# A change to a kernel

A Trainium2 kernel in raw Bass. Each change is traced through the code before it is run; then its result is given, and at the end why.

## The inputs

The reference program's inputs, by name, type and shape:

~~~text
x: float32 [8, 256, 512]
ctx_2048: float32 [8, 256, 512]
L0_attn_Wq: float32 [2048, 512]
L0_attn_bq: float32 [2048]
L0_attn_Wk: float32 [512, 512]
L0_attn_bk: float32 [512]
L0_attn_Wv: float32 [512, 512]
L0_attn_bv: float32 [512]
L0_attn_Wo: float32 [512, 2048]
L0_xattn_ssm_kernel: float32 [32, 512]
L0_xattn_D: float32 [32]
L0_ffn_gate_w: float32 [1408, 512]
L0_ffn_up_w: float32 [1408, 512]
L0_ffn_down_w: float32 [512, 1408]
L0_ffn_gate_s: float32 [1408]
L0_ffn_up_s: float32 [1408]
L0_ffn_down_s: float32 [512]
L1_attn_Wqkv: float32 [512, 1536]
L1_attn_q_ln_scale: float32 [512]
L1_attn_k_ln_scale: float32 [512]
L1_attn_out_W: float32 [512, 512]
L1_xattn_gamma: float32 []
L1_ffn_Wr: float32 [512, 8]
L1_ffn_br: float32 [8]
L1_ffn_Wd: float32 [8, 512, 16]
L1_ffn_bd: float32 [8, 16]
L1_ffn_Wu: float32 [8, 16, 512]
L1_ffn_bu: float32 [8, 512]
~~~

## The kernel

This version passes the check below. Parts that the changes do not touch are left out, as marked.

~~~python
from contextlib import ExitStack
import concourse.bass as bass
from concourse import mybir
P = 128
B, S, D = 8, 256, 512
T = S // P
KT = D // P
EPS = 1e-5
RING = 3 * 2 * D
F32 = mybir.dt.float32
F32R = mybir.dt.float32r
ALU = mybir.AluOpType
# ... lines 13 to 17 left out
        self.sems = []
        self.x0 = ctx.enter_context(nc.sbuf_tensor("x0", [P, T, D], F32))
        self.ring = ctx.enter_context(nc.sbuf_tensor("ring", [P, RING], F32))
        self.ident = ctx.enter_context(nc.sbuf_tensor("ident", [P, P], F32))
# ... lines 22 to 24 left out
        self.sems.append(self.nc.alloc_semaphore(name=name))
        return self.sems[-1]
    def clear(self):
        self.nc.clear_and_free_semaphores(self.sems)
        self.nc.all_engine_barrier()
        self.sems = []
# ... lines 31 to 37 left out
def over_batches(eng, body, tail=None):
    for b in range(B):
        body(b, b % 2, b == 0, b == B - 1)
    if tail:
        tail(B, 0)
# ... lines 43 to 47 left out
    def __init__(self, core, name, ahead, parts):
        self.pieces = [(dram, hi, lo) for dram, (hi, lo) in zip(ahead.weights, parts, strict=True)]
        self.buf, self.depth, self.loaded = ahead.buf, ahead.depth, ahead.loaded
        self.hi_done = core.sem(f"{name}_hi_done")
        self.lo_done = core.sem(f"{name}_lo_done")
    def load(self, sp, start=0, end=None):
        for n in range(max(start, self.depth), end or len(self.pieces)):
            sp.wait_ge(self.lo_done, n - self.depth + 1)
            sp.dma_start(self.buf(n), self.pieces[n][0]).then_inc(self.loaded[n % self.depth], 16)
    def round_hi(self, act, start, end):
        for n in range(start, end):
            act.wait_ge(self.loaded[n % self.depth], 16 * (n // self.depth + 1))
            act.activation(self.pieces[n][1], self.buf(n), ACT.Copy).then_inc(self.hi_done, 1)
    def take_lo(self, dve, start, end):
        for n in range(start, end):
            dve.wait_ge(self.hi_done, n + 1)
            dve.tensor_tensor(self.pieces[n][2], self.buf(n), self.pieces[n][1], ALU.subtract).then_inc(self.lo_done, 1)
class Ahead:
    def __init__(self, core, name, src, weights=(), size=RING, depth=None):
        self.core, self.src, self.weights, self.size, self.depth = core, src, weights, size, depth or RING // size
        self.x_loaded = core.nc.alloc_semaphore(name=f"{name}_x_loaded0")
        self.loaded = [core.nc.alloc_semaphore(name=f"{name}_w_loaded{i}") for i in range(self.depth if weights else 0)]
# ... lines 70 to 83 left out
        self.core, self.src = core, src
        sb = lambda n, s, dt: ctx.enter_context(nc.sbuf_tensor(f"{name}_{n}", s, dt))
        self.x = [core.x0, sb("x1", [P, T, D], F32)]
        self.hi = [sb(f"xt_hi{u}", [P, KT, S], F32R) for u in range(2)]
        self.lo = [sb(f"xt_lo{u}", [P, KT, S], F32R) for u in range(2)]
        self.bank = ctx.enter_context(nc.psum_tensor(f"{name}_xt_psum", [P, 2, S], F32))
# ... lines 90 to 93 left out
    def load(self, sp, b, u):
        sp.dma_start(self.x[u][:], rows(self.src, b)).then_inc(self.loaded[u], 16)
    def wait_loaded(self, eng, b, u):
        eng.wait_ge(self.loaded[u], 16 * (b // 2) + 16 if ints(b) else 8 * (b - u) + 16)
    def turn(self, pe, b, u, halves=(0, 1)):
# ... lines 99 to 107 left out
    def round_hi(self, act, b, u, halves=(0, 1)):
        for r in halves:
            act.wait_ge(self.turned, 2 * b + r + 1)
            act.activation(self.hi[u][:, 2 * r:2 * r + 2, :], self.bank[:], ACT.Copy).then_inc(self.hi_done, 1)
    def take_lo(self, dve, b, u, halves=(0, 1)):
        for r in halves:
            dve.wait_ge(self.hi_done, 2 * b + r + 1)
            dve.tensor_tensor(self.lo[u][:, 2 * r:2 * r + 2, :], self.bank[:],
                              self.hi[u][:, 2 * r:2 * r + 2, :], ALU.subtract).then_inc(self.lo_done, 1)
# ... lines 117 to 121 left out
        self.core, self.dst = core, dst
        sb = lambda n, s: ctx.enter_context(nc.sbuf_tensor(f"{name}_{n}", s, F32))
# ... lines 124 to 134 left out
        self.stored = core.sem(f"{name}_stored")
# ... lines 136 to 143 left out
    def power(self, pool, b):
        pool.wait_ge(self.mv_done, T * b + T)
        wait_from(pool, self.y_done, T * b)
        pool.tensor_tensor(self.rstd[:], self.mv[:, :, 1], self.core.eps[:], ALU.add).then_inc(self.eps_added, 1)
        pool.wait_ge(self.eps_added, b + 1)
        pool.tensor_tensor(self.rstd[:], self.rstd[:], self.core.minus_half[:], ALU.pow).then_inc(self.rstd_done, 1)
# ... lines 150 to 157 left out
    def store(self, sp, b, row=None, r=None):
# ... lines 159 to 177 left out
H0, KVH, HD = 16, 4, 128
# ... lines 179 to 184 left out
def l0_keys_values(core, ahead, after, kv, x, bk, bv):
    nc = core.nc
    with ExitStack() as ctx:
        sb = lambda n, s, dt=F32: ctx.enter_context(nc.sbuf_tensor(n, s, dt))
        pb = lambda n, s: ctx.enter_context(nc.psum_tensor(n, s, F32))
        W = KVH * HD
        wk = [sb(f"wk_{x}", [P, KT, W], F32R) for x in ("hi", "lo")]
        wv = [sb(f"wv_{x}", [P, KT, W], F32R) for x in ("hi", "lo")]
        split = Split(core, "wkv", ahead, [(w[0][:, k:k + 2, :], w[1][:, k:k + 2, :]) for w in (wk, wv) for k in (0, 2)])
        xt = Transposed(core, ctx, "a1", x, ahead)
# ... lines 195 to 205 left out
        with nc.Block() as block:
# ... lines 207 to 268 left out
            def _(pe):
# ... lines 270 to 290 left out
                def body(b, u, first, last):
# ... lines 292 to 297 left out
                    if first:
                        pe.wait_ge(split.lo_done, len(split.pieces))
                    for t in range(T):
                        if not last:
# ... lines 302 to 314 stand in the diff
        xt = Transposed(core, ctx, "a2", x, ahead)
        norm = Norm(core, ctx, "n1", y)
        bq_col, bq1 = sb("bq_col", [P, H0]), sb("bq1", [P, H0])
        ex = [sb(f"ex{j}", [P, 2, S]) for j in range(2)]
# ... lines 319 to 326 stand in the diff
        q_mm, eq_done, mq_done, sq_done = (core.sem(n) for n in ("q_mm", "eq_done", "mq_done", "sq_done"))
        a_mm, dn_done, rn_done, at_done = (core.sem(n) for n in ("a_mm", "dn_done", "rn_done", "at_done"))
# ... lines 329 to 333 left out
        with nc.Block() as block:
            @block.sync
            def _(sp):
# ... lines 337 to 340 left out
                def body(b, u, first, last):
                    norm.store(sp, b)
                    if not last and not (ints(b) and b >= B - 2):
                        xt.load(sp, b + 2, u)
                for b in range(B - 1):
                    body(b, b % 2, b == 0, b == B - 2)
# ... lines 347 to 359 stand in the diff
                split.round_hi(act, 0, 2)
                def scale(b, p):
# ... lines 362 to 373 left out
                def body(b, u, first, last):
                    for p, attend, _ in steps(b, first):
# ... lines 376 to 379 left out
                        act.activation(ex[p % 2][:], ex[p % 2][:], ACT.Exp).then_inc(eq_done, 1)
                        if p in (4, 6) and not last:
# ... lines 382 to 391 stand in the diff
                dve.wait_ge(bq_loaded, 16)
                dve.tensor_scalar(bq1[:], bq_col[:], 1.0, None, ALU.add).then_inc(bq1_set, 1)
# ... lines 394 to 447 left out
            def _(pe):
# ... lines 449 to 490 left out
                def body(b, u, first, last):
                    xt.wait_ready(pe, b)
                    for p, now, before in steps(b, first):
# ... lines 494 to 500 left out
                        for c, r in now:
# ... lines 502 to 512 stand in the diff
NCOL = PAIRS * B
LB = D // P
HB = HI * B
PAD = P
WIN = 12 * B
# ... lines 518 to 525 stand in the diff
    nc = core.nc
    with nc.sbuf_tensor("kpad", [HC, PAD + D], F32) as kpad, nc.sbuf_tensor("dcol", [HC, 1], F32) as dcol:
        zeroed, loaded, added, stored = (core.sem(f"kpad_{n}") for n in ("zeroed", "loaded", "added", "stored"))
# ... lines 529 to 544 left out
def pair_rows(dram, p):
    return dram.rearrange("(b s) d -> s b d", b=B)[2 * HI * p:2 * HI * (p + 1)]
class MixerAhead(Ahead):
# ... lines 548 to 583 stand in the diff
        gu_ps = [pb(f"gu_ps{k}", [P, 2, S]) for k in range(2)]
        d_ps = [pb(f"d_ps{t}", [P, D]) for t in range(T)]
        xt_ps = pb("m_xt_ps", [P, 2, S])
# ... lines 587 to 598 stand in the diff
        gu_mm, sg_done, hm_done, hh_done, hl_done, d_mm, d_scaled, added = (s(n) for n in (
# ... lines 600 to 674 stand in the diff
                store(NB - 1)
                sp.wait_ge(stored[(NB - 1) % 3], 32 * ((NB - 1) // 3 + 1))
# ... lines 677 to 691 stand in the diff
                        pool.wait_ge(y2_done, p)
                    pool.tensor_tensor(rstd2[:], mv2[:, 1:2], core.eps[:, 0:1], ALU.add).then_inc(ve2_done, 1)
                    pool.wait_ge(ve2_done, p + 1)
                    pool.tensor_tensor(rstd2[:], rstd2[:], core.minus_half[:, 0:1], ALU.pow).then_inc(rstd2_done, 1)
                def block_power(m):
                    pool.wait_ge(mv3_done, T * m + T)
                    if m:
                        pool.wait_ge(y3_done, T * m)
# ... lines 700 to 710 stand in the diff
                        block_power(m - 1)
# ... lines 712 to 725 stand in the diff
                        if h >= 3:
                            act.wait_ge(pr_done, h - 2)
# ... lines 728 to 748 stand in the diff
                        if m:
                            act.wait_ge(gu_mm, NJ * m)
                        act.activation(xh[:, 2 * r:2 * r + 2, :], xt_ps[:], ACT.Copy).then_inc(xh_done, 1)
# ... lines 752 to 757 left out
                def round_h(m, j):
# ... lines 759 to 762 left out
                    act.activation(hh[n % 2][:], hm[:], ACT.Copy).then_inc(hh_done, 1)
                def conv(t):
# ... lines 765 to 781 stand in the diff
                        if t is not None:
# ... lines 783 to 786 left out
                    if t is not None and j != 0:
                        conv(t)
# ... lines 789 to 796 stand in the diff
                    dve.wait_ge(low_done, h + 1)
                    dve.tensor_tensor(around(y, 0, WIN, 5), around(y, 0, WIN, 5), around(q, 4 * B, B, 5), ALU.mult)\
# ... lines 799 to 805 stand in the diff
                    dve.wait_ge(fold_done, 3 * h + 1)
                    dve.tensor_tensor(around(y, WIN, WIN, 2), around(y, WIN, WIN, 2), around(y, 3 * WIN, WIN, 2), ALU.add)\
                       .then_inc(fold_done, 1)
                    dve.wait_ge(fold_done, 3 * h + 2)
                    dve.tensor_tensor(at(1), at(1), at(2), ALU.add).then_inc(fold_done, 1)
                    dve.wait_ge(fold_done, 3 * h + 3)
# ... lines 812 to 824 left out
                def pair_apply(p):
                    m, t = divmod(p, T)
                    r = xb[m % 3][:, t, :]
                    dve.wait_ge(rstd2_done, p + 1)
                    dve.tensor_scalar(r, r, mv2[:, 0:1], rstd2[:], ALU.subtract, ALU.mult).then_inc(y2_done, 1)
# ... lines 830 to 860 left out
                def apply(m):
                    dve.wait_ge(rstd3_done, m + 1)
                    r = xb[m % 3]
                    for t in range(T):
                        dve.tensor_scalar(r[:, t, :], r[:, t, :], mv3[:, t, 0:1], rstd3[:, t:t + 1],
                                          ALU.subtract, ALU.mult).then_inc(y3_done, 1)
                def conv(t):
                    if t % 2 and 3 <= t <= NU + 1:
# ... lines 869 to 881 stand in the diff
                        if m:
# ... lines 883 to 897 left out
            def _(pe):
                tr_free = []
                def turn(src, sem, freed):
                    if tr_free:
                        pe.wait_ge(*tr_free.pop())
                    for k in range(LB):
                        last = pe.transpose(tr[:, k, :], src[k], core.ident[:])
# ... lines 905 to 913 stand in the diff
                    turn([xb[m % 3][:, t, k * P:(k + 1) * P] for k in range(LB)], q_turned, (q_copied, p + 1))
                def turn_o(p):
# ... lines 916 to 933 stand in the diff
                    if t < NU:
                        unit(t)
# ... lines 936 to 963 left out
                def down(m, j):
                    n = NJ * m + j
                    if m == 0:
                        pe.wait_ge(split.lo_done, 3 * j + 3)
# ... lines 968 to 970 left out
                    for t in range(T):
                        ts = slice(t * P, (t + 1) * P)
# ... lines 973 to 979 stand in the diff
                        if m:
                            down(m - 1, NJ - 1)
# ... lines 982 to 994 left out
NG, GH = 4, 4
# ... lines 996 to 1003 left out
        sb = lambda n, s, dt=F32: ctx.enter_context(nc.sbuf_tensor(n, s, dt))
        pb = lambda n, s: ctx.enter_context(nc.psum_tensor(n, s, F32))
        w = [sb(f"wqkv_{x}", [P, KT, 3, D], F32R) for x in ("hi", "lo")]
        wo = [sb(f"wout_{x}", [P, KT, D], F32R) for x in ("hi", "lo")]
        split = Split(core, "wqkvo", ahead, [[part[:, k:k + 2, i, :] for part in w] for i in range(3) for k in (0, 2)]
                      + [[part[:, k:k + 2, :] for part in wo] for k in (0, 2)])
        norm = Norm(core, ctx, "n4", y)
        xb = [core.x0, sb("d_x1", [P, T, D])]
        xh = [sb(f"d_xt_hi{u}", [P, KT, S], F32R) for u in range(2)]
        xl = [sb(f"d_xt_lo{u}", [P, KT, S], F32R) for u in range(2)]
# ... lines 1014 to 1030 left out
        sums = [sb(f"sums{i}", [P, T, GH]) for i in range(2)]
# ... lines 1032 to 1046 left out
        x_loaded = [ahead.x_loaded, s("x_loaded1")]
# ... lines 1048 to 1050 left out
        rq_done, kn_done, q_turned, k_turned = s("rq_done"), s("kn_done"), s("q_turned"), s("k_turned")
        q_copied, k_copied = s("q_copied"), s("k_copied")
# ... lines 1053 to 1076 left out
                def load(b):
                    sp.dma_start(xb[b % 2][:], rows(x, b)).then_inc(x_loaded[b % 2], 16)
# ... lines 1079 to 1377 left out
                def turn_q(b, t, n=0):
                    in_spare(2 if b else t, n, q_copied, T * b + t + 1)
                    pe.wait_ge(p_free[unit_bank(b, 0, t)], unit_count(b, 0, t))
                    for g in range(NG):
                        last = pe.transpose(q_bank(b, t)[:, g, :], qn[t][:, g * P:(g + 1) * P], core.ident[:])
                    last.then_inc(q_turned, 1)
# ... lines 1384 to 1478 left out
HT = P // CX
XSCALE = CX ** -0.5
NQ = D // P
# ... lines 1482 to 1486 left out
        sb = lambda n, s, dt=F32: ctx.enter_context(nc.sbuf_tensor(n, s, dt))
        pb = lambda n, s: ctx.enter_context(nc.psum_tensor(n, s, F32))
        norm = Norm(core, ctx, "n5", y)
# ... lines 1490 to 1492 left out
        parts = {n: sb(f"e_{n}", [P, T, D], F32R) for n in ("xh", "xl", "ch", "cl")}
# ... lines 1494 to 1499 left out
        sums = [sb(f"e_sums{i}", [P, HT, NQ]) for i in range(2)]
# ... lines 1501 to 1509 left out
        x_loaded, c_loaded, g_loaded = [ahead.x_loaded, s("x1")], [ahead.loaded[0], s("c1")], s("g_loaded")
# ... lines 1511 to 1514 left out
        c_turned, m_read, s_mm, nb_done, e_done = (s(n) for n in (
            "c_turned", "m_read", "s_mm", "nb_done", "e_done"))
# ... lines 1517 to 1535 left out
        def take_lo(eng, b, u, n):
            hi, done, lo, src, mine = (("xh", xh_done, "xl", xs, xl_done) if n == "xl"
                                       else ("ch", ch_done, "cl", cs, cl_done))
            eng.wait_ge(done, b + 1)
            eng.tensor_tensor(parts[lo][:], src[u][:], parts[hi][:], ALU.subtract).then_inc(mine, 1)
# ... lines 1541 to 1544 left out
                def load(b, u):
                    sp.dma_start(xs[u][:], rows(x, b)).then_inc(x_loaded[u], 16)
                    sp.dma_start(cs[u][:], rows(ctx_in, b)).then_inc(c_loaded[u], 16)
# ... lines 1548 to 1609 left out
                def context(b, u, r):
                    act.wait_ge(c_turned, 2 * b + r + 1)
                    wait_from(act, v_mm, T * (b - 1))
                    act.activation(vt[u][:, 2 * r:2 * r + 2, :].rearrange("p k s -> p (k s)"), m_ps[:], ACT.Copy)\
                       .then_inc(m_read, 1)
# ... lines 1615 to 1792 left out
        sb = lambda n, s, dt=F32: ctx.enter_context(nc.sbuf_tensor(n, s, dt))
        pb = lambda n, s: ctx.enter_context(nc.psum_tensor(n, s, F32))
        norm = Norm(core, ctx, "n6", y)
# ... lines 1796 to 1819 left out
        x_loaded, xr_loaded = [ahead.x_loaded, s("x1")], [s("xr0"), s("xr1")]
# ... lines 1821 to 1830 left out
                def load(b, u):
                    sp.dma_start(xs[u][:], rows(x, b)).then_inc(x_loaded[u], 16)
# ... lines 1833 to 1882 left out
                def body(b, u, first, last):
                    if not last:
                        turned(b + 1, 1 - u)
                    if not first:
                        hidden(b - 1, 1 - u)
                    exponential(b)
# ... lines 1889 to 2020 left out
def decoder(nc, x, ctx, ctx_rev, wqT, bq, wkT, bk, wvT, bv, woT, ssm_kernel, d_skip, gateT, upT, downT, gate_s,
            up_s, down_s, wqkv, q_scale, k_scale, wout, gamma, wr, br, wdn, bd, wup, bu, out):
    with ExitStack() as stack:
        core = Core(nc, stack)
        between = [nc.dram_tensor(f"x_after_{i}", (B * S, D), F32, kind="Internal").ap() for i in range(1, 6)]
        padded = nc.dram_tensor("padded_kernels", (HC, PAD + D), F32, kind="Internal").ap()
        to_kv = Ahead(core, "a1", x, kv_weights(wkT, wvT), 2 * D)
        to_attention = Ahead(core, "a2", x, qo_weights(wqT, woT), 2 * D)
        to_mixer = MixerAhead(core, "b", ctx_rev, ffn_weights(gateT, upT, downT), D, 3)
        to_causal = Ahead(core, "d", between[2], qkvo_weights(wqkv, wout), 2 * D)
        to_cross = Ahead(core, "e", between[3], [rows(ctx, 0)], 2 * D)
# ... lines 2032 to 2042 stand in the diff
        l1_experts(core, to_experts, between[4], out, wr, br, wdn, bd, wup, bu)
def kernel(x, ctx_2048, L0_attn_Wq, L0_attn_bq, L0_attn_Wk, L0_attn_bk, L0_attn_Wv, L0_attn_bv, L0_attn_Wo,
# ... lines 2045 to 2056 left out
    context = tokens(ctx_2048)
# ... lines 2058 to 2073 left out
    args = [nc.dram_tensor(name, a.shape, mybir.dt.from_np(a.dtype), kind="ExternalInput").ap()
            for name, a in arrays.items()]
    args.append(nc.dram_tensor("out_x", (B * S, D), F32, kind="ExternalOutput").ap())
    decoder(nc, *args)
    return run(nc, [arrays], core_ids=[0]).results[0]["out_x"].reshape(B, S, D)
~~~

## The check

Each version is built for the chip and then run in the instruction-level simulator with its race detector on. The run must end, and the outputs must be finite and agree with the reference within bounds. A version can fail by a data race, a semaphore race, a deadlock, NaN or inf, wrong values, a read of memory that it has not written, or a refusal by the build. The simulator fills memory that was never written with NaN and refuses most reads of bytes that still belong to an earlier tile.

## Change 1, to the kernel above

~~~diff
--- before.py
+++ after.py
@@ -302,13 +302,13 @@
                             xt.turn(pe, b + 1, 1 - u, [t])
                         project(wv, v_ps, v_mm, v_done, b, u, [t])
                 over_batches(pe, body, lambda b, u: products(b - 1))
-def l0_attention(core, ahead, after, kv, x, y, bq):
+def l0_attention(core, ahead, after, kv, x, y, bq, first_heads):
     nc = core.nc
     NP = H0 // 2
     with ExitStack() as ctx:
         sb = lambda n, s, dt=F32: ctx.enter_context(nc.sbuf_tensor(n, s, dt))
         pb = lambda n, s: ctx.enter_context(nc.psum_tensor(n, s, F32))
-        wq = [sb(f"wq_{x}", [P, KT, H0 * HD], F32R) for x in ("hi", "lo")]
+        wq = first_heads.wq
         wo = [sb(f"wo_{x}", [P, H0, D], F32R) for x in ("hi", "lo")]
         split = Split(core, "wqo", ahead, [part for p in range(NP) for part in (
             [w[:, :, 2 * p * HD:(2 * p + 2) * HD] for w in wq], [w[:, 2 * p:2 * p + 2, :] for w in wo])])
@@ -319,8 +319,11 @@
         at = sb("at", [P, T, 2 * HD])
         rn = sb("rn", [P, T, 2])
         th, tl = sb("th", [P, 2, S], F32R), sb("tl", [P, 2, S], F32R)
-        q_ps = [pb(f"q_ps{j}", [P, 2, S]) for j in range(2)]
-        a_ps = [pb(f"a_ps{t}", [P, 2, 256]) for t in range(T)]
+        q_pair, a_pair = pb("q_ps", [P, 2, 2, S]), pb("a_ps", [P, T, 2, 256])
+        q_ps = [q_pair[:, j, :, :] for j in range(2)]
+        a_ps = [a_pair[:, t, :, :] for t in range(T)]
+        y_ps = [pair[:].rearrange("p j h n -> p j (h n)") for pair in (q_pair, a_pair)]
+        c_bank = xt.bank[:].rearrange("p k (t n) -> p (k t) n", t=T)
         t_ps = pb("t_ps", [P, 2, S])
         o_ps = [pb(f"o_ps{t}", [P, D]) for t in range(T)]
         bq_loaded, bq1_set = core.sem("bq_loaded"), core.sem("bq1_set")
@@ -347,13 +350,23 @@
                 sp.wait_ge(norm.stored, 16)
                 after.load_x(sp)
                 after.load_weights(sp)
+                sp.wait_ge(q_mm, NP * B)
+                first_heads.windows(sp, 0)
+                first_heads.windows(sp, 1)
+                first_heads.context(sp, 2)
                 body(B - 1, 1, False, True)
+                first_heads.windows(sp, 2)
                 sp.wait_ge(norm.stored, 16 * B)
+                first_heads.queries(sp, 0)
+                first_heads.queries(sp, 1)
+                first_heads.windows(sp, 3)
             @block.gpsimd
             def _(pool):
-                def body(b, u, first, last):
+                for b in range(B - 1):
                     norm.power(pool, b)
-                over_batches(pool, body)
+                for h in range(4):
+                    first_heads.products(pool, h)
+                norm.power(pool, B - 1)
             @block.scalar
             def _(act):
                 xt.round_hi(act, 0, 0)
@@ -382,10 +395,20 @@
                             xt.round_hi(act, b + 1, 1 - u, [p // 2 - 2])
                         for c, r in attend:
                             scale(c, r)
+                            if b == B - 1 and p == NP - 1:
+                                act.wait_ge(q_mm, NP * B)
+                                first_heads.copy_c(act, 0, c_bank)
                             round_t(c, r)
                 def tail(b, u):
                     scale(b - 1, NP - 1)
+                    for h in range(2):
+                        first_heads.squares(act, h)
                     round_t(b - 1, NP - 1)
+                    first_heads.copy_c(act, 1, c_bank)
+                    for h in range(2, 4):
+                        first_heads.squares(act, h)
+                    for t in range(4):
+                        first_heads.copy_y(act, t, y_ps[t % 2])
                 over_batches(act, body, tail)
             @block.vector
             def _(dve):
@@ -502,11 +525,19 @@
                             turn(c, r)
                         if p in (3, 5) and not last:
                             xt.turn(pe, b + 1, 1 - u, [(p - 3) // 2])
+                        if p == 5 and last:
+                            first_heads.turn_c(pe, 0, c_bank)
                 def tail(b, u):
                     attend(b - 1, NP - 1)
                     project_out(b - 1, NP - 2)
                     turn(b - 1, NP - 1)
+                    pe.wait_ge(first_heads.c_copied, 1)
+                    first_heads.turn_c(pe, 1, c_bank)
                     project_out(b - 1, NP - 1)
+                    for t in range(4):
+                        if t >= 2:
+                            pe.wait_ge(first_heads.ys_done, t - 1)
+                        first_heads.unit(pe, t, y_ps[t % 2])
                 over_batches(pe, body, tail)
 HC, HI = 32, 8
 PAIRS = HI * (HI + 1) // 2
@@ -518,8 +549,10 @@
 EXT = 3 * B
 XCOL = 4 * WIN + HB
 NU = 2 * HC
-UP = 13
+UP = 12
+UP_PIECES = 10
 SLOTS_WITH_UNIT = (0, 1, 3, 4, 5, 7, 8, 9)
+FIRST_SLOTS = (0, 1, 2, 3, 4, 5, 7, 8, 9)
 NB = HC // 4
 LAST_TICK = 4 * (HC // 2 - 1) + 8
 def pad_kernels(core, kernel, dskip, padded):
@@ -548,36 +581,143 @@
     def load_x(self, sp):
         for p in range(2):
             sp.dma_start(self.core.x0[:, p, :], pair_rows(self.src, p)).then_inc(self.x_loaded, 16)
+def around(tile, first, step, count):
+    whole = tile if len(tile.ap) == 3 else tile.rearrange("p k r n -> p k (r n)")
+    start = whole[:, :, first:first + 1]
+    return bass.AP(tensor=start.tensor, offset=start.offset,
+                   ap=[list(start.ap[0]), list(start.ap[1]), [step, count], [1, HB]])
+SHARED = 2 * 4 * KT * H0 * HD
+class Convolution:
+    def __init__(self, core, start, ahead, x, ctx_rev, padded):
+        self.core, self.ahead = core, ahead
+        self.x, self.ctx_rev, self.padded = x, ctx_rev, padded
+        place = [start]
+        def take(name, shape, dt=F32):
+            tile = core.nc.alloc_sbuf_tensor_at(name, shape, dt, offset=place[0])
+            size = 4
+            for n in shape[1:]:
+                size *= n
+            place[0] += size
+            return tile
+        self.wq = [take(f"wq_{i}", [P, KT, H0 * HD], F32R) for i in ("hi", "lo")]
+        assert place[0] == start + SHARED
+        place[0] = start
+        self.wd_lo = take("wd_lo", [P, NJ, D], F32R)
+        place[0] -= 2 * 4 * LB * XCOL
+        self.early = [take(f"ccy{k}", [P, LB, XCOL]) for k in (2, 3)]
+        self.steady = [take(f"ccy{k}", [P, LB, XCOL]) for k in range(2)]
+        self.ct = take("ct", [P, LB, 2, 2, HB])
+        self.toep = [take(f"toep{k}", [P, D]) for k in range(2)]
+        self.xb = [take(f"m_x{k}", [P, T, D]) for k in range(2)]
+        self.crow = take("c_row", [P, D])
+        self.qt = [take(f"qt{k}", [P, LB, 2, HB]) for k in range(2)]
+        self.ot = take("ot", [P, LB, P])
+        self.xh = take("m_xt_hi", [P, KT, S], F32R)
+        assert place[0] <= start + SHARED
+        self.sems = []
+        def s(n):
+            self.sems.append(core.nc.alloc_semaphore(name="m_" + n))
+            return self.sems[-1]
+        self.c_loaded, self.toep_loaded = s("c_loaded"), [s("toep_loaded0"), s("toep_loaded1")]
+        self.q_loaded = [[s(f"q_loaded{k}{t}") for t in range(T)] for k in range(3)]
+        self.c_turned, self.c_copied, self.cc_done, self.sq_done = s("c_turned"), s("c_copied"), s("cc_done"), s("sq_done")
+        self.conv_mm, self.ys_done, self.ot_done = s("conv_mm"), s("ys_done"), s("ot_done")
+        self.stored = [s(f"stored{k}") for k in range(3)]
+    def ccy(self, h):
+        return self.early[h % 2] if h in (2, 3) else self.steady[h % 2]
+    def wait_free(self, eng, h):
+        if h >= 4:
+            eng.wait_ge(self.ot_done, h - 3 if h < 6 else h - 1)
+    def windows(self, sp, h):
+        row = self.padded[h:h + 1, 1:1 + D]
+        if h >= 2:
+            sp.wait_ge(self.conv_mm, 2 * h - 2)
+        sp.dma_start(self.toep[h % 2][:], bass.AP(tensor=row.tensor, offset=row.offset, ap=[[1, P], [1, D]]))\
+          .then_inc(self.toep_loaded[h % 2], 16)
+    def queries(self, sp, p):
+        m, t = divmod(p, T)
+        if m >= 3:
+            sp.wait_ge(self.stored[m % 3], 32 * (m // 3))
+        elif m == 2:
+            sp.wait_ge(self.c_turned, 2)
+        xb = (self.xb + [self.core.x0])[m % 3]
+        sp.dma_start(xb[:, t, :], pair_rows(self.x, p)).then_inc(self.q_loaded[m % 3][t], 16)
+    def context(self, sp, p):
+        if p > 2:
+            sp.wait_ge(self.c_turned, p)
+        sp.dma_start(self.crow[:], pair_rows(self.ctx_rev, p)).then_inc(self.c_loaded, 16)
+    def products(self, pool, h):
+        p = h // 2
+        c, out = self.ct[:, :, h % 2, :, :], self.ccy(h)
+        self.wait_free(pool, h)
+        pool.wait_ge(self.c_copied, p + 1)
+        pool.tensor_tensor(out[:, :, 0:HB // 2], c[:, :, 0, 0:HB // 2], c[:, :, 0, HB // 2:HB], ALU.mult)
+        pool.tensor_tensor(out[:, :, HB // 2:HB // 2 + 3 * HB].rearrange("p k (r n) -> p k r n", r=3),
+                           around(c, 0, 0, 3), around(c, 5 * B, B, 3), ALU.mult).then_inc(self.cc_done, 1)
+    def copy_c(self, act, p, bank):
+        act.wait_ge(self.c_turned, p + 1)
+        if p:
+            act.wait_ge(self.cc_done, 2 * p)
+            act.wait_ge(self.sq_done, 2 * p)
+        act.activation(self.ct[:].rearrange("p k h r n -> p (k h) r n"),
+                       bank.rearrange("p k (h n) -> p (k h) n", h=2).unsqueeze(2).to_broadcast([P, 2 * LB, 2, HB]),
+                       ACT.Copy).then_inc(self.c_copied, 1)
+    def squares(self, act, h):
+        self.wait_free(act, h)
+        act.wait_ge(self.c_copied, h // 2 + 1)
+        act.activation(self.ccy(h)[:, :, NCOL - HB:NCOL], self.ct[:, :, h % 2, 0, :], ACT.Square).then_inc(self.sq_done, 1)
+    def copy_y(self, act, t, yp):
+        h, half = divmod(t, 2)
+        act.wait_ge(self.conv_mm, t + 1)
+        y = self.ccy(h)[:, 2 - 2 * half:4 - 2 * half, :]
+        slots = yp[:, :, HB // 2:NCOL].rearrange("p k (r n) -> p k r n", r=4)
+        act.activation(y[:, :, 0:HB].rearrange("p k (r n) -> p k r n", r=2),
+                       yp[:, :, 0:HB // 2].unsqueeze(2).to_broadcast([P, 2, 2, HB // 2]), ACT.Copy)
+        act.activation(around(y, WIN, WIN, 4), slots, ACT.Copy)
+        act.activation(around(y, WIN + HB, WIN, 3)[:, :, :, 0:EXT], slots[:, :, 0:3, 0:EXT], ACT.Copy)\
+           .then_inc(self.ys_done, 1)
+    def turn_c(self, pe, p, bank):
+        pe.wait_ge(*((self.ahead.x_loaded, 32) if p < 2 else (self.c_loaded, 16 * (p - 1))))
+        src = self.core.x0[:, p, :] if p < 2 else self.crow[:]
+        for k in range(LB):
+            last = pe.transpose(bank[:, k, :], src[:, k * P:(k + 1) * P], self.core.ident[:])
+        last.then_inc(self.c_turned, 1)
+    def unit(self, pe, t, yp):
+        h, half = divmod(t, 2)
+        if half == 0:
+            pe.wait_ge(self.cc_done, h + 1)
+            pe.wait_ge(self.sq_done, h + 1)
+            pe.wait_ge(self.toep_loaded[h % 2], 16 * (h // 2) + 16)
+        for lo in (2 - 2 * half, 3 - 2 * half):
+            for li in range(lo + 1):
+                last = pe.matmul(yp[:, lo % 2, 0:NCOL], self.toep[h % 2][:, (lo - li) * P:(lo - li + 1) * P],
+                                 self.ccy(h)[:, li, 0:NCOL], start=(li == 0), stop=(li == lo))
+        last.then_inc(self.conv_mm, 1)
 INTER = 1408
 NJ = INTER // P
 def ffn_weights(gateT, upT, downT):
     return [piece for j in range(NJ) for piece in (
         blocks_of(gateT, 0, KT, slice(j * P, (j + 1) * P)), blocks_of(upT, 0, KT, slice(j * P, (j + 1) * P)),
         blocks_of(downT, j, 1, slice(0, D)))]
-def l0_mixer(core, ahead, after, x, y, ctx_rev, padded, gs, us, ds):
+def l0_mixer(core, ahead, after, cv, x, y, gs, us, ds):
     nc = core.nc
     with ExitStack() as ctx:
         sb = lambda n, s, dt=F32: ctx.enter_context(nc.sbuf_tensor(n, s, dt))
         pb = lambda n, s: ctx.enter_context(nc.psum_tensor(n, s, F32))
         wg = [sb(f"wg_{x}", [P, KT, INTER], F32R) for x in ("hi", "lo")]
         wu = [sb(f"wu_{x}", [P, KT, INTER], F32R) for x in ("hi", "lo")]
-        wd = [sb(f"wd_{x}", [P, NJ, D], F32R) for x in ("hi", "lo")]
+        wd = [sb("wd_hi", [P, NJ, D], F32R), cv.wd_lo]
         split = Split(core, "wgud", ahead, [part for j in range(NJ) for part in (
             [w[:, :, j * P:(j + 1) * P] for w in wg], [w[:, :, j * P:(j + 1) * P] for w in wu],
             [w[:, j:j + 1, :] for w in wd])])
         gs_col, us_col, ds_row = sb("gs_col", [P, NJ]), sb("us_col", [P, NJ]), sb("ds_row", [P, D])
-        xb = [sb("m_x0", [P, T, D]), sb("m_x1", [P, T, D]), core.x0]
-        crow = sb("c_row", [P, D])
-        ct = sb("ct", [P, LB, 2, 2, HB])
-        qt = [sb("qt0", [P, LB, 2, HB]), sb("qt1", [P, LB, 2, HB]),
-              core.ring[:, 3 * D:4 * D].rearrange("p (k r n) -> p k r n", k=LB, r=2)]
-        toep = [sb(f"toep{k}", [P, D]) for k in range(2)]
-        ccy = [sb(f"ccy{k}", [P, LB, XCOL]) for k in range(2)]
+        xb = cv.xb + [core.x0]
+        qt = cv.qt + [core.ring[:, 3 * D:4 * D].rearrange("p (k r n) -> p k r n", k=LB, r=2)]
         low = core.ring[:, 4 * D:4 * D + LB * 3 * HB].rearrange("p (k r n) -> p k r n", k=LB, r=3)
-        ot = sb("ot", [P, LB, P])
+        ot, xh = cv.ot, cv.xh
         st2, mv2, rstd2 = sb("m_st2", [P, 6]), sb("m_mv2", [P, 2]), sb("m_rstd2", [P, 1])
         st3, mv3, rstd3 = sb("m_st3", [P, T, 6]), sb("m_mv3", [P, T, 2]), sb("m_rstd3", [P, T])
-        xh, xl = sb("m_xt_hi", [P, KT, S], F32R), sb("m_xt_lo", [P, KT, S], F32R)
+        xl = sb("m_xt_lo", [P, KT, S], F32R)
         sg, hm = sb("sg", [P, S]), sb("hm", [P, S])
         hh = [sb(f"hh{k}", [P, S], F32R) for k in range(2)]
         hl = [sb(f"hl{k}", [P, S], F32R) for k in range(2)]
@@ -587,12 +727,10 @@
         tr = pb("m_tr_ps", [P, LB, P])
         yp = pb("yp", [P, 2, 512])
         s = lambda n: core.sem("m_" + n)
-        c_loaded, q_loaded = s("c_loaded"), [[s(f"q_loaded{k}{t}") for t in range(T)] for k in range(3)]
-        toep_loaded, scales_loaded = [s("toep_loaded0"), s("toep_loaded1")], s("scales_loaded")
-        c_turned, q_turned, o_turned = s("c_turned"), s("q_turned"), s("o_turned")
-        c_copied, q_copied, o_added = s("c_copied"), s("q_copied"), s("o_added")
-        cc_done, sq_done, conv_mm, ys_done = s("cc_done"), s("sq_done"), s("conv_mm"), s("ys_done")
-        low_done, pr_done, fold_done, ot_done = s("low_done"), s("pr_done"), s("fold_done"), s("ot_done")
+        q_loaded, ot_done, stored = cv.q_loaded, cv.ot_done, cv.stored
+        scales_loaded = s("scales_loaded")
+        q_turned, o_turned, q_copied, o_added = s("q_turned"), s("o_turned"), s("q_copied"), s("o_added")
+        low_done, pr_done, fold_done = s("low_done"), s("pr_done"), s("fold_done")
         st2_done, mv2_done, ve2_done, rstd2_done, y2_done = (s(n) for n in (
             "st2_done", "mv2_done", "ve2_done", "rstd2_done", "y2_done"))
         x_turned, xh_done, xl_done = s("x_turned"), s("xh_done"), s("xl_done")
@@ -600,75 +738,58 @@
             "gu_mm", "sg_done", "hm_done", "hh_done", "hl_done", "d_mm", "d_scaled", "added"))
         st3_done, mv3_done, ve3_done, rstd3_done, y3_done = (s(n) for n in (
             "st3_done", "mv3_done", "ve3_done", "rstd3_done", "y3_done"))
-        stored = [s(f"stored{k}") for k in range(3)]
-        def around(tile, first, step, count):
-            whole = tile if len(tile.ap) == 3 else tile.rearrange("p k r n -> p k (r n)")
-            start = whole[:, :, first:first + 1]
-            return bass.AP(tensor=start.tensor, offset=start.offset,
-                           ap=[list(start.ap[0]), list(start.ap[1]), [step, count], [1, HB]])
         def schedule():
-            for t in range(UP):
-                yield None, None, t
             t = UP
             for m in range(NB):
                 for j in range(NJ):
-                    if j in SLOTS_WITH_UNIT and t <= LAST_TICK:
+                    if j in (FIRST_SLOTS if m == 0 else SLOTS_WITH_UNIT) and t <= LAST_TICK:
                         yield m, j, t
                         t += 1
                     else:
                         yield m, j, None
-        def pieces(m, j, t):
-            if m is None:
-                return range(t, t + 1)
-            return range(UP + 2 * j, min(UP + 2 * j + 2, len(split.pieces))) if m == 0 else range(0)
+        def pieces(m, j):
+            return range(UP_PIECES + 2 * j + (j > 6), UP_PIECES + 2 * j + 2 + (j >= 6)) if m == 0 else range(0)
         def heads_at(t):
             return (t + 1) // 2 if t % 2 and 3 <= t <= 2 * HC - 3 else None
         with nc.Block() as block:
             @block.sync
             def _(sp):
-                def windows(h):
-                    row = padded[h:h + 1, 1:1 + D]
-                    if h >= 2:
-                        sp.wait_ge(conv_mm, 2 * h - 2)
-                    sp.dma_start(toep[h % 2][:], bass.AP(tensor=row.tensor, offset=row.offset, ap=[[1, P], [1, D]]))\
-                      .then_inc(toep_loaded[h % 2], 16)
-                def queries(p):
-                    m, t = divmod(p, T)
-                    if m >= 3:
-                        sp.wait_ge(stored[m % 3], 32 * (m // 3))
-                    elif m == 2:
-                        sp.wait_ge(c_turned, 2)
-                    sp.dma_start(xb[m % 3][:, t, :], pair_rows(x, p)).then_inc(q_loaded[m % 3][t], 16)
-                def context(p):
-                    if p > 2:
-                        sp.wait_ge(c_turned, p)
-                    sp.dma_start(crow[:], pair_rows(ctx_rev, p)).then_inc(c_loaded, 16)
                 def store(m):
                     sp.wait_ge(y3_done, T * m + T)
                     for t in range(T):
                         sp.dma_start(pair_rows(y, T * m + t), xb[m % 3][:, t, :]).then_inc(stored[m % 3], 16)
-                windows(0)
-                windows(1)
-                for p in range(3):
-                    queries(p)
-                context(2)
+                def piece(n):
+                    if n + split.depth < len(split.pieces):
+                        split.load(sp, n + split.depth, n + split.depth + 1)
+                cv.queries(sp, 2)
+                cv.queries(sp, 3)
                 sp.dma_start(gs_col[:], gs).then_inc(scales_loaded, 16)
                 sp.dma_start(us_col[:], us).then_inc(scales_loaded, 16)
                 sp.dma_start(ds_row[:], ds.partition_broadcast(P)).then_inc(scales_loaded, 16)
+                piece(0)
+                cv.windows(sp, 4)
+                piece(1)
+                cv.context(sp, 3)
+                piece(2)
+                cv.windows(sp, 5)
+                piece(3)
+                piece(4)
+                cv.windows(sp, 6)
+                piece(5)
+                cv.context(sp, 4)
+                for n in range(6, UP_PIECES):
+                    piece(n)
                 for m, j, t in schedule():
-                    if t is not None and t % 2 == 0 and 2 <= t // 2 + 1 < HC:
-                        windows(t // 2 + 1)
-                    if t is not None and t % 4 == 2 and 3 <= (t + 6) // 4 < HC // 2:
-                        context((t + 6) // 4)
+                    if t is not None and t % 2 == 0 and t // 2 + 1 < HC:
+                        cv.windows(sp, t // 2 + 1)
+                    if t is not None and t % 4 == 2 and (t + 6) // 4 < HC // 2:
+                        cv.context(sp, (t + 6) // 4)
                     if m is not None and j == 2 and m >= 1:
                         store(m - 1)
-                    if t is not None and t % 4 == 2 and 3 <= (t + 2) // 4 + 1 < HC // 2 and (t + 2) // 4 + 1 < 4:
-                        queries((t + 2) // 4 + 1)
-                    if t is not None and t % 4 == 3 and 4 <= (t + 1) // 4 < HC // 2:
-                        queries((t + 1) // 4)
-                    for n in pieces(m, j, t):
-                        if n + split.depth < len(split.pieces):
-                            split.load(sp, n + split.depth, n + split.depth + 1)
+                    if t is not None and t % 4 == 3 and (t + 1) // 4 < HC // 2:
+                        cv.queries(sp, (t + 1) // 4)
+                    for n in pieces(m, j):
+                        piece(n)
                 for k in range(2):
                     sp.wait_ge(stored[(NB - 2 - k) % 3], 32 * ((NB - 2 - k) // 3 + 1))
                 after.load_weights(sp)
@@ -677,15 +798,6 @@
                 after.load_x(sp)
             @block.gpsimd
             def _(pool):
-                def products(h):
-                    p = h // 2
-                    c, out = ct[:, :, h % 2, :, :], ccy[h % 2]
-                    if h >= 2:
-                        pool.wait_ge(ot_done, h - 1)
-                    pool.wait_ge(c_copied, p + 1)
-                    pool.tensor_tensor(out[:, :, 0:HB // 2], c[:, :, 0, 0:HB // 2], c[:, :, 0, HB // 2:HB], ALU.mult)
-                    pool.tensor_tensor(out[:, :, HB // 2:HB // 2 + 3 * HB].rearrange("p k (r n) -> p k r n", r=3),
-                                       around(c, 0, 0, 3), around(c, 5 * B, B, 3), ALU.mult).then_inc(cc_done, 1)
                 def pair_power(p):
                     pool.wait_ge(mv2_done, p + 1)
                     if p:
@@ -700,11 +812,14 @@
                     pool.tensor_tensor(rstd3[:], mv3[:, :, 1], core.eps[:], ALU.add).then_inc(ve3_done, 1)
                     pool.wait_ge(ve3_done, m + 1)
                     pool.tensor_tensor(rstd3[:], rstd3[:], core.minus_half[:], ALU.pow).then_inc(rstd3_done, 1)
-                products(0)
-                products(1)
+                cv.products(pool, 4)
+                cv.products(pool, 5)
+                pair_power(0)
+                pair_power(1)
+                cv.products(pool, 6)
                 for m, j, t in schedule():
                     if t is not None and heads_at(t):
-                        products(heads_at(t))
+                        cv.products(pool, heads_at(t))
                     if t is not None and t % 4 == 3 and t >= 7:
                         pair_power((t - 7) // 4)
                     if m is not None and j == 1 and m >= 1:
@@ -712,14 +827,6 @@
                 block_power(NB - 1)
             @block.scalar
             def _(act):
-                def copy_c(p):
-                    act.wait_ge(c_turned, p + 1)
-                    if p:
-                        act.wait_ge(cc_done, 2 * p)
-                        act.wait_ge(sq_done, 2 * p)
-                    act.activation(ct[:].rearrange("p k h r n -> p (k h) r n"),
-                                   tr[:].rearrange("p k (h n) -> p (k h) n", h=2).unsqueeze(2).to_broadcast([P, 2 * LB, 2, HB]),
-                                   ACT.Copy).then_inc(c_copied, 1)
                 def copy_q(p):
                     act.wait_ge(q_turned, p + 1)
                     for h in (2 * p, 2 * p + 1):
@@ -728,21 +835,6 @@
                         half = tr[:, :, h % 2 * HB:h % 2 * HB + HB]
                         act.activation(qt[h % 3][:], half.unsqueeze(2).to_broadcast([P, LB, 2, HB]), ACT.Copy)\
                            .then_inc(q_copied, 1)
-                def squares(h):
-                    if h >= 2:
-                        act.wait_ge(ot_done, h - 1)
-                    act.wait_ge(c_copied, h // 2 + 1)
-                    act.activation(ccy[h % 2][:, :, NCOL - HB:NCOL], ct[:, :, h % 2, 0, :], ACT.Square).then_inc(sq_done, 1)
-                def copy_y(t):
-                    h, half = divmod(t, 2)
-                    act.wait_ge(conv_mm, t + 1)
-                    y = ccy[h % 2][:, 2 - 2 * half:4 - 2 * half, :]
-                    slots = yp[:, :, HB // 2:NCOL].rearrange("p k (r n) -> p k r n", r=4)
-                    act.activation(y[:, :, 0:HB].rearrange("p k (r n) -> p k r n", r=2),
-                                   yp[:, :, 0:HB // 2].unsqueeze(2).to_broadcast([P, 2, 2, HB // 2]), ACT.Copy)
-                    act.activation(around(y, WIN, WIN, 4), slots, ACT.Copy)
-                    act.activation(around(y, WIN + HB, WIN, 3)[:, :, :, 0:EXT], slots[:, :, 0:3, 0:EXT], ACT.Copy)\
-                       .then_inc(ys_done, 1)
                 def round_x(m):
                     for r in range(2):
                         act.wait_ge(x_turned, 2 * m + r + 1)
@@ -765,17 +857,39 @@
                     if t % 4 == 0 and t // 4 < HC // 2:
                         copy_q(t // 4)
                     if t < NU:
-                        copy_y(t)
+                        cv.copy_y(act, t, yp[:])
                     if heads_at(t):
-                        squares(heads_at(t))
+                        cv.squares(act, heads_at(t))
                     if t % 4 == 1 and (t + 3) // 4 < HC // 2:
-                        copy_c((t + 3) // 4)
-                copy_c(0)
-                squares(0)
-                squares(1)
+                        cv.copy_c(act, (t + 3) // 4, tr[:])
+                copy_q(0)
+                split.round_hi(act, 0, 1)
+                cv.copy_y(act, 4, yp[:])
+                copy_q(1)
+                split.round_hi(act, 1, 2)
+                cv.copy_y(act, 5, yp[:])
+                cv.copy_c(act, 2, tr[:])
+                split.round_hi(act, 2, 3)
+                cv.squares(act, 4)
+                cv.copy_y(act, 6, yp[:])
+                split.round_hi(act, 3, 4)
+                cv.squares(act, 5)
+                cv.copy_y(act, 7, yp[:])
+                split.round_hi(act, 4, 6)
+                cv.copy_y(act, 8, yp[:])
+                copy_q(2)
+                split.round_hi(act, 6, 7)
+                cv.copy_y(act, 9, yp[:])
+                cv.copy_c(act, 3, tr[:])
+                split.round_hi(act, 7, 8)
+                cv.copy_y(act, 10, yp[:])
+                split.round_hi(act, 8, 9)
+                cv.copy_y(act, 11, yp[:])
+                cv.squares(act, 6)
+                split.round_hi(act, 9, 10)
                 act.wait_ge(scales_loaded, 48)
                 for m, j, t in schedule():
-                    for n in pieces(m, j, t):
+                    for n in pieces(m, j):
                         split.round_hi(act, n, n + 1)
                     if m is not None and j == 0:
                         round_x(m)
@@ -789,8 +903,8 @@
             @block.vector
             def _(dve):
                 def terms(h):
-                    y, q = ccy[h % 2][:], qt[h % 3][:]
-                    dve.wait_ge(ys_done, 2 * h + 2)
+                    y, q = cv.ccy(h)[:], qt[h % 3][:]
+                    dve.wait_ge(cv.ys_done, 2 * h + 2)
                     dve.wait_ge(q_copied, h + 1)
                     dve.tensor_tensor(low, around(y, WIN + 3 * B, WIN - B, 3), around(q, 3 * B, -B, 3), ALU.mult)\
                        .then_inc(low_done, 1)
@@ -799,7 +913,7 @@
                        .then_inc(pr_done, 1)
                 def sums(h):
                     p, base = h // 2, h % 2 * HB
-                    y = ccy[h % 2][:]
+                    y = cv.ccy(h)[:]
                     at = lambda k: y[:, :, k * WIN:k * WIN + HB]
                     dve.wait_ge(pr_done, h + 1)
                     dve.tensor_tensor(around(y, WIN, WIN, 3), around(y, WIN, WIN, 3), low, ALU.add).then_inc(fold_done, 1)
@@ -869,13 +983,35 @@
                         sums((t - 3) // 2)
                     if t % 4 == 3 and t >= 7:
                         pair_statistics((t - 7) // 4)
-                    if t % 4 == 0 and t >= 8:
+                    if t % 4 == 0 and t > UP:
                         pair_apply((t - 8) // 4)
                     if t % 2 == 0 and 2 <= t <= NU:
                         terms(t // 2 - 1)
+                terms(0)
+                split.take_lo(dve, 0, 1)
+                terms(1)
+                sums(0)
+                split.take_lo(dve, 1, 2)
+                sums(1)
+                terms(2)
+                split.take_lo(dve, 2, 3)
+                terms(3)
+                pair_statistics(0)
+                sums(2)
+                split.take_lo(dve, 3, 4)
+                sums(3)
+                pair_apply(0)
+                split.take_lo(dve, 4, 6)
+                pair_statistics(1)
+                split.take_lo(dve, 6, 7)
+                terms(4)
+                pair_apply(1)
+                split.take_lo(dve, 7, 8)
+                sums(4)
+                split.take_lo(dve, 8, 10)
                 dve.wait_ge(scales_loaded, 48)
                 for m, j, t in schedule():
-                    for n in pieces(m, j, t):
+                    for n in pieces(m, j):
                         split.take_lo(dve, n, n + 1)
                     if m is not None and j == 0:
                         lo_x(m, 0)
@@ -905,9 +1041,9 @@
                     last.then_inc(sem, 1)
                     tr_free.append(freed)
                 def turn_c(p):
-                    pe.wait_ge(*((ahead.x_loaded, 32) if p < 2 else (c_loaded, 16 * (p - 1))))
-                    src = core.x0[:, p, :] if p < 2 else crow[:]
-                    turn([src[:, k * P:(k + 1) * P] for k in range(LB)], c_turned, (c_copied, p + 1))
+                    pe.wait_ge(*tr_free.pop())
+                    cv.turn_c(pe, p, tr[:])
+                    tr_free.append((cv.c_copied, p + 1))
                 def turn_q(p):
                     m, t = divmod(p, T)
                     pe.wait_ge(q_loaded[m % 3][t], 16 * (m // 3 + 1))
@@ -916,18 +1052,8 @@
                     pe.wait_ge(ot_done, 2 * p + 2)
                     turn([ot[:, k, :] for k in range(LB)], o_turned, (o_added, p + 1))
                 def unit(t):
-                    h, half = divmod(t, 2)
-                    if half == 0:
-                        pe.wait_ge(cc_done, h + 1)
-                        pe.wait_ge(sq_done, h + 1)
-                        pe.wait_ge(toep_loaded[h % 2], 16 * (h // 2) + 16)
-                    if t:
-                        pe.wait_ge(ys_done, t)
-                    for lo in (2 - 2 * half, 3 - 2 * half):
-                        for li in range(lo + 1):
-                            last = pe.matmul(yp[:, lo % 2, 0:NCOL], toep[h % 2][:, (lo - li) * P:(lo - li + 1) * P],
-                                             ccy[h % 2][:, li, 0:NCOL], start=(li == 0), stop=(li == lo))
-                    last.then_inc(conv_mm, 1)
+                    pe.wait_ge(cv.ys_done, t)
+                    cv.unit(pe, t, yp[:])
                 def conv(t):
                     if t % 4 == 0 and t // 4 < HC // 2:
                         turn_q(t // 4)
@@ -973,7 +1099,21 @@
                         last = three_pass(pe, d_ps[t][:], hh[n % 2][:, ts], hl[n % 2][:, ts], wd[0][:, j, :], wd[1][:, j, :],
                                           j == 0, j == NJ - 1)
                     last.then_inc(d_mm, 1)
-                turn_c(0)
+                turn_q(0)
+                unit(4)
+                turn_q(1)
+                unit(5)
+                turn_c(2)
+                unit(6)
+                unit(7)
+                turn_o(0)
+                unit(8)
+                turn_q(2)
+                unit(9)
+                turn_c(3)
+                unit(10)
+                turn_o(1)
+                unit(11)
                 for m, j, t in schedule():
                     if m is not None and j == 0:
                         turn_x(m, 0)
@@ -2032,11 +2172,15 @@
         to_experts = Ahead(core, "f", between[4])
         constants(core, to_kv)
         pad_kernels(core, ssm_kernel, d_skip, padded)
-        with nc.sbuf_tensor("kv", [P, B, KVH, HD + 1], F32) as kv:
-            l0_keys_values(core, to_kv, to_attention, kv, x, bk, bv)
-            l0_attention(core, to_attention, to_mixer, kv, x, between[0], bq)
-        core.clear()
-        l0_mixer(core, to_mixer, to_causal, between[0], between[2], ctx_rev, padded, gate_s, up_s, down_s)
+        start = -(-nc.sbuf_base // 32) * 32
+        with nc.sbuf_tensor("shared", [P, SHARED // 4], F32):
+            cv = Convolution(core, start, to_mixer, between[0], ctx_rev, padded)
+            with nc.sbuf_tensor("kv", [P, B, KVH, HD + 1], F32) as kv:
+                l0_keys_values(core, to_kv, to_attention, kv, x, bk, bv)
+                l0_attention(core, to_attention, to_mixer, kv, x, between[0], bq, cv)
+            core.clear()
+            core.sems += cv.sems
+            l0_mixer(core, to_mixer, to_causal, cv, between[0], between[2], gate_s, up_s, down_s)
         core.clear()
         l1_attention(core, to_causal, to_cross, between[2], between[3], q_scale, k_scale)
         l1_cross(core, to_cross, to_experts, between[3], ctx, between[4], gamma)
~~~

### Trace

1. Hunks in order.
- `l0_attention`: `wq` comes from `first_heads`. `q_ps`/`a_ps` become views of two 2-bank tensors, and `y_ps`, `c_bank` are added.
- SP, Pool, ACT and PE of attention: windows 0..3, context 2, queries 0 and 1, products and squares 0..3, `copy_c`/`turn_c` 0 and 1, units 0..3.
- Constants: `UP = 12`, `UP_PIECES = 10`, `FIRST_SLOTS`.
- `Convolution`: fixed SBUF placement inside `shared`, its own semaphores, methods.
- `l0_mixer`: takes tiles and semaphores from `cv`. The tick loop for t < UP is replaced by straight-line prologues on SP, Pool, ACT, DVE and PE.
- `decoder`: allocates `shared`, builds `cv`, adds `cv.sems` after the clear.

2. Placement in bytes.
- `wq` is 2 * 32768 = 65536 = `SHARED`.
- Second layout: `wd_lo` 0..22528, then back 14336. Early ccy 8192..22528, steady ccy to 36864, `ct` to 40960, `toep` to 45056, `xb` to 53248, `crow` to 55296, `qt` to 59392, `ot` to 61440, `xh` to 65536.
- Both asserts hold. The mixer's former tiles sum to the same 65536, so space does not grow.

3. Do early ccy and `wd_lo` collide? Early covers `wd_lo` j = 4..10. Piece 14 (j = 4) is taken at m = 0, j = 2, since `pieces` gives 10,11 / 12,13 / 14,15. On DVE that follows `sums(3)`, whose head was read by PE before `ys_done` 8. That overlap is ordered.

4. Is `wq` free when attention overwrites it? SP has `sp.wait_ge(q_mm, NP * B)` before windows. ACT has `act.wait_ge(q_mm, NP * B)` before `copy_c(act, 0, ...)`, and Pool's products and the squares wait on `c_copied`. All writers follow the last query projection.

5. Attention PSUM. `c_bank` is one 2 KiB bank as [P, 4, 128]. Batch 7's transposes were consumed before `xt.wait_ready(pe, 7)`, and `turn_c(1)` waits `c_copied` 1. Units 0 and 2 use the q banks, units 1 and 3 the a banks, with `ys_done >= t - 1` between reuses. The hand-off from the last attention reads depends on the waits in the left-out `turn` and `attend` lines; nothing printed contradicts it.

6. Does attention hang? Pool: products 0 and 1 need `c_copied` 1. ACT then does squares 0 and 1, `copy_c(1)` needs `c_turned` 2, `cc_done` 2, `sq_done` 2. PE reaches `turn_c(1)` with only `c_copied` 1. Products 2 and 3 then go, and `power(7)` follows. `turn_c(0)` at p = 5 needs `load_x`, which needs the y of batch 6; the DVE position of that apply is left out. No cycle appears in the printed lines.

7. Semaphores. `cv` semaphores are outside `core.sems` until after the clear, so their counts survive: conv_mm 4, ys_done 4, cc_done 4, sq_done 4, c_copied 2. `wait_free` gives ot_done 1, 2 for heads 4, 5 and 5, 6 for heads 6, 7, matching the last user of each steady tile.

8. Mixer `tr` reuse. `tr` is one bank. The first `turn_q(0)` finds `tr_free` empty, and nothing is pending in it. It then records the freed pair from `turn([...], q_turned, (q_copied, p + 1))`, which is (q_copied, 1).
How far does `q_copied` move for one pair? In `copy_q(p)` the loop is `for h in (2 * p, 2 * p + 1)` and each `act.activation(qt[h % 3][:], half...)` has `.then_inc(q_copied, 1)`. DVE's `dve.wait_ge(q_copied, h + 1)` confirms a count per head. Pair 0 is fully read only at 2, pair 1 at 4.

9. What made the weak threshold harmless before? ACT tick t did `copy_q(t // 4)` and then `copy_y(t)`. PE's `unit(t + 1)` waits `ys_done >= t + 1`, meaning `copy_y(t)` finished, which on ACT's strict FIFO comes after both halves. With t = 0: turn_q(0), unit(0), then unit(1) waits ys_done 1, later than both reads. A turn that follows unit(t + 1) was thus covered; the exact place of `turn_c` in old `conv` is partly left out.

10. New PE order: `turn_q(0)`, `unit(4)`, `turn_q(1)`, `unit(5)`, `turn_c(2)`. `unit(4)` waits `ys_done >= 4`, already met in attention, so it says nothing about `copy_q(0)`. `turn_q(1)` then waits `q_loaded[0][1] >= 16`, filled from attention, and `q_copied >= 1`. That value comes from head 0's copy alone.
ACT is then starting head 1's copy, reading `tr[:, :, 64:128]`, with no wait before it (h = 1 < 3). PE's transposes overwrite all of `tr[:, k, :]`. Nothing orders head 1's read with those writes.

11. Next trip. `turn_q(1)` leaves (q_copied, 2). `unit(5)` waits ys_done 5, `copy_y(4)`, which ACT issues before `copy_q(1)`. `turn_c(2)` waits `q_copied >= 2`, already true from pair 0, and c_loaded 16. So it may rewrite `tr` while `copy_q(1)` has yet to read heads 2 and 3; head 3 even waits `pr_done >= 1`. The missing order occurs again, and wrong queries could result. The Trainium skill's PSUM page says a PE write and a ScalarE access in one bank and quadrant at once is a collision, so disjoint halves would not help either.

12. Could another wait order head 1's read first? Between the two turns PE waits cc_done 5, sq_done 5? No: `unit(4)` is head 2, so cc_done 3, sq_done 3 and toep 32, all attention work or an SP load. None follows ACT's `copy_q(0)`. The gap stands.

13. Remaining places. SP: windows 4, 5, 6 wait conv_mm 6, 8, 10, then t = 12 gives window 7; queries resume at t = 15 with 4. First block takes t = 12..20, as before from 21 on. ACT, DVE and Pool prologues interleave with no cycle found: `squares(5)`, ahead of `copy_y(7)`, needs ot_done 2, produced by sums(1) ahead of it.

14. Weighing. The unordered pair in steps 10 and 11 exists on every schedule and sits at the start of the mixer. Wrong values are only a possible consequence, after the race detector's view of it. The residual doubt is the left-out attention lines. The forecast is a data race on `tr`, PE transposes against ACT's `copy_q` reads.

Verdict before the run: it fails with a data race (chance of passing: 7 in 100).

### Result

The version failed with a data race.

~~~text
PsumBankConflict: PSUM bank conflict (core 0): PE WRITE(m_tr_ps) and the earlier Activation READ(m_tr_ps) both use PSUM bank 5, partitions 0-31, and nothing orders them: the earlier instruction is Activation instruction #488 and engine PE is only synchronized with Activation instructions through #487.
Prior Instruction I-6957 : ACT Activation out=[dt.float32@qt1_123_set:[[512, 128], [1, 512]]] in=[dt.float32@m_tr_ps_set+64:[[512, 128], [128, 4], [0, 2], [1, 64]], 0, 1, 0] func=ActivationFunctionType.Copy  update:S[m_q_copied]++1
Current Instruction I-9329 :  PE Matmult wait:S[m_q_copied]>=1 out=[dt.float32@m_tr_ps_set:[[512, 128], [1, 128]]] in=[dt.float32@ident_set:[[128, 128], [1, 128]], dt.float32@m_x0_119_set+512:[[1024, 128], [1, 128]]] start_tensor_calc=True stop_tensor_calc=True is_transpose=True tile_size=(128, 128) tile_position=(0, 0) 
~~~

## Trying a fix

Steps 8 and 10 found it: ACT's read at `m_tr_ps_set+64` is head 1's copy into `qt1`; PE's transpose carries only `m_q_copied>=1`. The repair must wait for both heads at every `turn_q`, including step 11's gap, so the recorded threshold becomes `2 * p + 2`.

~~~diff
--- before.py
+++ after.py
@@ -1048,5 +1048,5 @@
                     m, t = divmod(p, T)
                     pe.wait_ge(q_loaded[m % 3][t], 16 * (m // 3 + 1))
-                    turn([xb[m % 3][:, t, k * P:(k + 1) * P] for k in range(LB)], q_turned, (q_copied, p + 1))
+                    turn([xb[m % 3][:, t, k * P:(k + 1) * P] for k in range(LB)], q_turned, (q_copied, 2 * p + 2))
                 def turn_o(p):
                     pe.wait_ge(ot_done, 2 * p + 2)
~~~

The turns after pairs 0, 1 and 2 now wait for counts 2, 4 and 6, so `tr` is rewritten only after both halves are read. The new risk is a cycle: heads 3, 4 and 5 need `pr_done` 1, 2 and 3, which `terms(0)` to `terms(2)` supply without the waiting turns. In the tick loop the order already existed. A later fault in the mixer, or in left-out lines, remains the doubt. Chance of passing: 83 in 100.

The patched version gave wrong values.

~~~text
output 0 (8, 256, 512): relative error 2.521e-01 (under 2e-2 is asked for); farthest at (6, 0, 286): -3.2399773597717285 for 2.146657705307007
~~~

### A second try, on top of the first

The first fault is gone: no race is reported, and another fault that it hid now shows. `low` is one buffer in `core.ring`: `terms(h)` fills it and `sums(h)` adds it. The old ticks ran `terms(0)` at t = 2, `sums(0)` at t = 3, `terms(1)` at t = 4. The new DVE prologue puts `terms(1)` before `sums(0)` and `terms(3)` before `sums(2)`, so heads 0 and 2 add the `low` of heads 1 and 3. DVE's waits on `low_done`, `pr_done` and `fold_done` order these accesses, so this is legal for the race detector but wrong in value. Head 0 holds sequence rows 0 to 7, which fits the farthest error at (6, 0, 286). Each `sums` must precede the next `terms`; reordering needs no second buffer. `terms(4)` and `sums(4)` already stand so.

~~~diff
--- before.py
+++ after.py
@@ -990,13 +990,13 @@
                 terms(0)
                 split.take_lo(dve, 0, 1)
+                sums(0)
                 terms(1)
-                sums(0)
                 split.take_lo(dve, 1, 2)
                 sums(1)
                 terms(2)
                 split.take_lo(dve, 2, 3)
-                terms(3)
                 pair_statistics(0)
                 sums(2)
+                terms(3)
                 split.take_lo(dve, 3, 4)
                 sums(3)
~~~

Every `low` is now added before the next head overwrites it, as in the ticks. The counts stay the same. The risk is a cycle from the moved calls: `sums(0)` needs only head 0's work, `pair_statistics(0)` follows `turn_o(0)`, which needs `ot_done` 2, and the printed prologue waits before `terms(3)` need at most `pr_done` 3, which `terms(2)` gives. A further hidden wrong value is the remaining doubt. Chance of passing: 90 in 100.

The patched version passed the check.

The passing run clears the wrong values, with the earlier race already gone (the patched version was not run on a chip). Together the edits cure both faults; the two moves in DVE's order were not tested one without the other. "Without the waiting turns" is too broad: `terms(2)` needs `q_copied` 3, hence `turn_q(1)`. The forecasts on tick order, on what `sums(0)` needs and on `pair_statistics(0)` following `turn_o(0)` rest partly on left-out lines.

## Why change 1 failed

A write that reuses a bank has to be ordered after every read of it by another engine in the same quadrant, by its own wait's count, through another wait or by a barrier. Here no other wait was left, the code counts per head, and the PSUM page names the hazard. Before, `copy_y` behind `copy_q` in ACT's queue covered the low threshold. On a chip, overlapping accesses could raise `PSUM_COLLISION` and spoil data (not run). The second rule is that a single buffer is read before its next fill; the tick order kept it.

The trace in hindsight. Step 10 decided the race; steps 8, 9 and 12 supply the count, the lost cover and the missing alternative. Step 13 looked at the DVE prologue for cycles only and missed that `terms(1)` and `terms(3)` refill `low` too early: the absence of a cycle or race says nothing of values computed in the wrong order on one engine. Step 14 therefore placed the whole remaining doubt in left-out attention lines, while this fault stands in printed ones.

One clause of step 2 is too broad: the space does not grow in the mixer, but `l0_keys_values` now runs inside `shared` and holds 65536 bytes per partition more than before, which the build accepted. The second instance in step 11, `turn_c(2)` after `copy_q(1)`, comes from the same line and is closed in the patched version, which waits for 4; its failure alone was not run. Steps 5 and 6 rested on left-out attention lines; the patched version clears those doubts in the simulator only.

To carry over. When an interleaved loop is unrolled into a hand-ordered prologue, compare each PSUM bank's release threshold with the number of increments its readers make: an unrelated wait may have covered a low one. Then check for each single buffer that every fill is read before the next, even on one engine, where a race detector sees nothing wrong once waits order the accesses.
